# Bounded number of in-flight indirect scatter DMAs on the GpSimd queue when token rows are written to the expert slots

A Trainium2 kernel in raw Bass, reviewed for correctness before it was run.

## The reference

~~~python
import numpy as np
import jax
import jax.numpy as jnp
def _softmax(x, axis=-1):
    return jax.nn.softmax(x, axis=axis)
def _gelu(x):
    return jax.nn.gelu(x, approximate=True)
def _silu(x):
    return jax.nn.silu(x)
def _sigmoid(x):
    return jax.nn.sigmoid(x)
def _layernorm(x, axis=-1, eps=1e-05):
    m = jnp.mean(x, axis=axis, keepdims=True)
    v = jnp.var(x, axis=axis, keepdims=True)
    return (x - m) / jnp.sqrt(v + eps)
def _scatter_add(tgt, idx, src, axis=0):
    return tgt.at[idx].add(src)
def _segment_sum(src, seg, n):
    return jax.ops.segment_sum(src, seg, n)
kernel_name = 'mk_xattn_ffn_d1_seqx_r4_d366f7'
def setup_inputs(seed: int=0):
    np.random.seed(seed)
    _w = jnp.asarray
    def _rec_inputs():
        import jax
        import jax.numpy as jnp
        _rk = jax.random.key(seed)
        x = 0.002226 + 0.9996 * jax.random.normal(jax.random.fold_in(_rk, 1), (2, 1024, 256), jnp.float32)
        _lenS = 1024 - jax.random.randint(jax.random.fold_in(_rk, 7), (2,), 0, max(1, 1024 // 4) + 1, jnp.int32)
        _lenS2 = 77 - jax.random.randint(jax.random.fold_in(_rk, 8), (2,), 0, max(1, 77 // 4) + 1, jnp.int32)
        _ctx_1024P = jax.random.normal(jax.random.fold_in(_rk, 11), (2, 16, 256), jnp.float32)
        _ctx_1024c = jax.random.dirichlet(jax.random.fold_in(_rk, 511), 0.3 * jnp.ones((16,), jnp.float32), (2, 77))
        _ctx_1024t = jnp.einsum('bsk,bkd->bsd', _ctx_1024c, _ctx_1024P)
        _ctx_1024t = _ctx_1024t * jax.lax.rsqrt(jnp.mean(jnp.square(_ctx_1024t)) + 1e-12) * 0.953939
        ctx_1024 = -0.000125008 + 0.999885 * (_ctx_1024t + 0.3 * jax.random.normal(jax.random.fold_in(_rk, 611), (2, 77, 256), jnp.float32))
        return (x, ctx_1024)
    x, ctx_1024 = _rec_inputs()
    def _L0_xattn_setup():
        import jax, jax.numpy as jnp
        import numpy as np
        EPS = 1e-05
        def layer_norm(x, g, b):
            mu = jnp.mean(x, axis=-1, keepdims=True)
            var = jnp.var(x, axis=-1, keepdims=True)
            return (x - mu) * jax.lax.rsqrt(var + EPS) * g + b
        key = jax.random.key(seed)
        ks = jax.random.split(key, 8)
        dim, heads, dim_head = (256, 16, 64)
        inner = heads * dim_head
        b, n, m = (8, 1024, 64)
        s = dim ** (-0.5)
        return {'x': jax.random.normal(ks[0], (b, n, dim), jnp.float32), 'latents': jax.random.normal(ks[1], (b, m, dim), jnp.float32), 'ln_m_g': jnp.ones((dim,), jnp.float32), 'ln_m_b': jnp.zeros((dim,), jnp.float32), 'ln_l_g': jnp.ones((dim,), jnp.float32), 'ln_l_b': jnp.zeros((dim,), jnp.float32), 'Wq': jax.random.normal(ks[2], (dim, inner), jnp.float32) * s, 'Wkv': jax.random.normal(ks[3], (dim, 2 * inner), jnp.float32) * s, 'Wout': jax.random.normal(ks[4], (inner, dim), jnp.float32) * s}
    _L0_xattn_all = _L0_xattn_setup()
    _L0_xattn_in = {k: v for k, v in _L0_xattn_all.items() if k in ('ln_m_g', 'ln_m_b', 'ln_l_g', 'ln_l_b', 'Wq', 'Wkv', 'Wout')}
    del _L0_xattn_all
    def _L0_ffn_setup():
        import jax, jax.numpy as jnp
        import numpy as np
        B, S, D = (2, 512, 256)
        E, G, K = (32, 8, 4)
        H, SH = (512, 512)
        CAP_FACTOR = 1.25
        def _l2norm(v):
            n = jnp.linalg.norm(v, axis=-1, keepdims=True)
            return v / jnp.maximum(n, 1e-12)
        key = jax.random.key(seed)
        ks = jax.random.split(key, 10)
        x = jax.random.normal(ks[0], (B, S, D), jnp.float32)
        group_centroids = jax.random.normal(ks[1], (G, D), jnp.float32) * 0.02
        expert_centroids = jax.random.normal(ks[2], (E, D), jnp.float32) * 0.02
        bias = jnp.zeros((E,), jnp.float32)
        sd_in = 1.0 / np.sqrt(D).astype(np.float32)
        sd_h = 1.0 / np.sqrt(H).astype(np.float32)
        wg = jax.random.normal(ks[3], (E, D, H), jnp.float32) * sd_in
        wu = jax.random.normal(ks[4], (E, D, H), jnp.float32) * sd_in
        wd = jax.random.normal(ks[5], (E, H, D), jnp.float32) * sd_h
        sg = jax.random.normal(ks[6], (D, SH), jnp.float32) * sd_in
        su = jax.random.normal(ks[7], (D, SH), jnp.float32) * sd_in
        sd_w = jax.random.normal(ks[8], (SH, D), jnp.float32) * sd_h
        return dict(x=x, group_centroids=group_centroids, expert_centroids=expert_centroids, bias=bias, wg=wg, wu=wu, wd=wd, sg=sg, su=su, sd=sd_w)
    _L0_ffn_all = _L0_ffn_setup()
    _L0_ffn_in = {k: v for k, v in _L0_ffn_all.items() if k in ('group_centroids', 'expert_centroids', 'bias', 'wg', 'wu', 'wd', 'sg', 'su', 'sd')}
    del _L0_ffn_all
    return {'x': x, 'ctx_1024': ctx_1024, 'L0_xattn_ln_m_g': _L0_xattn_in['ln_m_g'], 'L0_xattn_ln_m_b': _L0_xattn_in['ln_m_b'], 'L0_xattn_ln_l_g': _L0_xattn_in['ln_l_g'], 'L0_xattn_ln_l_b': _L0_xattn_in['ln_l_b'], 'L0_xattn_Wq': _L0_xattn_in['Wq'], 'L0_xattn_Wkv': _L0_xattn_in['Wkv'], 'L0_xattn_Wout': _L0_xattn_in['Wout'], 'L0_ffn_group_centroids': _L0_ffn_in['group_centroids'], 'L0_ffn_expert_centroids': _L0_ffn_in['expert_centroids'], 'L0_ffn_bias': _L0_ffn_in['bias'], 'L0_ffn_wg': _L0_ffn_in['wg'], 'L0_ffn_wu': _L0_ffn_in['wu'], 'L0_ffn_wd': _L0_ffn_in['wd'], 'L0_ffn_sg': _L0_ffn_in['sg'], 'L0_ffn_su': _L0_ffn_in['su'], 'L0_ffn_sd': _L0_ffn_in['sd']}
def reference(x, ctx_1024, L0_xattn_ln_m_g, L0_xattn_ln_m_b, L0_xattn_ln_l_g, L0_xattn_ln_l_b, L0_xattn_Wq, L0_xattn_Wkv, L0_xattn_Wout, L0_ffn_group_centroids, L0_ffn_expert_centroids, L0_ffn_bias, L0_ffn_wg, L0_ffn_wu, L0_ffn_wd, L0_ffn_sg, L0_ffn_su, L0_ffn_sd):
    import jax
    import jax.numpy as jnp
    def _L0_xattn_ref(x, latents, ln_m_g, ln_m_b, ln_l_g, ln_l_b, Wq, Wkv, Wout):
        import jax, jax.numpy as jnp
        import numpy as np
        EPS = 1e-05
        def layer_norm(x, g, b):
            mu = jnp.mean(x, axis=-1, keepdims=True)
            var = jnp.var(x, axis=-1, keepdims=True)
            return (x - mu) * jax.lax.rsqrt(var + EPS) * g + b
        heads, dim_head = (16, 64)
        scale = dim_head ** (-0.5)
        x = layer_norm(x, ln_m_g, ln_m_b)
        lat = layer_norm(latents, ln_l_g, ln_l_b)
        b, m, _ = lat.shape
        q = lat @ Wq
        kv_input = jnp.concatenate([x, lat], axis=1)
        kv = kv_input @ Wkv
        k, v = jnp.split(kv, 2, axis=-1)
        def split_heads(t):
            return t.reshape(t.shape[0], t.shape[1], heads, dim_head).transpose(0, 2, 1, 3)
        q, k, v = (split_heads(q), split_heads(k), split_heads(v))
        dots = jnp.einsum('bhid,bhjd->bhij', q, k) * scale
        attn = jax.nn.softmax(dots, axis=-1)
        out = jnp.einsum('bhij,bhjd->bhid', attn, v)
        out = out.transpose(0, 2, 1, 3).reshape(b, m, heads * dim_head)
        return out @ Wout
    def _L0_ffn_ref(x, group_centroids, expert_centroids, bias, wg, wu, wd, sg, su, sd):
        import jax, jax.numpy as jnp
        import numpy as np
        B, S, D = (2, 512, 256)
        E, G, K = (32, 8, 4)
        H, SH = (512, 512)
        CAP_FACTOR = 1.25
        def _l2norm(v):
            n = jnp.linalg.norm(v, axis=-1, keepdims=True)
            return v / jnp.maximum(n, 1e-12)
        b, s, d = x.shape
        xf = x.reshape(-1, d)
        N = xf.shape[0]
        shared = jax.nn.silu(xf @ sg) * (xf @ su) @ sd
        xn = _l2norm(xf)
        group_scores = xn @ _l2norm(group_centroids).T
        n_top_groups = max(1, G // 2)
        _, top_group_idx = jax.lax.top_k(group_scores, n_top_groups)
        expert_scores = xn @ _l2norm(expert_centroids).T + bias
        expert_to_group = jnp.arange(E) // (E // G)
        sel = jnp.zeros((N, G), xf.dtype).at[jnp.arange(N)[:, None], top_group_idx].set(1.0)
        group_mask = sel[:, expert_to_group]
        masked = expert_scores * group_mask + (1.0 - group_mask) * -1000000000.0
        top_scores, top_idx = jax.lax.top_k(masked, K)
        gates = jax.nn.softmax(top_scores, axis=-1)
        capacity = max(1, int(N / E * K * CAP_FACTOR))
        flat_e = top_idx.reshape(-1)
        flat_g = gates.reshape(-1)
        tok = jnp.repeat(jnp.arange(N), K)
        onehot = jax.nn.one_hot(flat_e, E, dtype=jnp.int32)
        pos = jnp.cumsum(onehot, axis=0)[jnp.arange(N * K), flat_e] - 1
        keep = pos < capacity
        e_s = jnp.where(keep, flat_e, E)
        p_s = jnp.where(keep, pos, 0)
        buf = jnp.zeros((E + 1, capacity, d), xf.dtype).at[e_s, p_s].set(xf[tok])[:E]
        h = jax.nn.silu(jnp.einsum('ecd,edh->ech', buf, wg)) * jnp.einsum('ecd,edh->ech', buf, wu)
        out_e = jnp.einsum('ech,ehd->ecd', h, wd)
        gathered = out_e[flat_e, jnp.minimum(pos, capacity - 1)]
        contrib = gathered * (flat_g * keep.astype(xf.dtype))[:, None]
        routed = jnp.zeros_like(xf).at[tok].add(contrib)
        return (shared + routed).reshape(b, s, d)
    x = x + _L0_xattn_ref(ctx_1024, _layernorm(x, axis=-1), L0_xattn_ln_m_g, L0_xattn_ln_m_b, L0_xattn_ln_l_g, L0_xattn_ln_l_b, L0_xattn_Wq, L0_xattn_Wkv, L0_xattn_Wout)
    x = x + _L0_ffn_ref(_layernorm(x, axis=-1), L0_ffn_group_centroids, L0_ffn_expert_centroids, L0_ffn_bias, L0_ffn_wg, L0_ffn_wu, L0_ffn_wd, L0_ffn_sg, L0_ffn_su, L0_ffn_sd)
    return x
_drawn_inputs = setup_inputs
def setup_inputs(seed=0):
    import zlib
    import numpy as np
    out = dict(_drawn_inputs(seed))
    spreads = {'L0_xattn_ln_m_g': (1.0, 0.2),
     'L0_xattn_ln_m_b': (0.0, 0.1),
     'L0_xattn_ln_l_g': (1.0, 0.2),
     'L0_xattn_ln_l_b': (0.0, 0.1),
     'L0_ffn_bias': (0.0, 0.1)}
    factors = {}
    for name, (base, spread) in spreads.items():
        noise = np.random.default_rng([zlib.crc32(name.encode()), seed]).standard_normal(out[name].shape)
        drawn = base * np.exp(spread * noise) if base else spread * noise
        out[name] = jnp.asarray(drawn.astype(out[name].dtype))
    for name, factor in factors.items():
        out[name] = (out[name] * factor).astype(out[name].dtype)
    return out
~~~

## The kernel before

This version passed the check below.

Parts that the change does not touch are left out, as marked.

~~~python
from contextlib import ExitStack
import concourse.bass as bass
from concourse import mybir
F32 = mybir.dt.float32
F32R = mybir.dt.float32r
I32 = mybir.dt.int32
U32 = mybir.dt.uint32
ALU = mybir.AluOpType
ACT = mybir.ActivationFunctionType
AX = mybir.AxisListType
P = 128
class Chain:
    def __init__(self, eng, sem):
        self.eng, self.sem, self.n = eng, sem, 0
    def done(self, ins):
        self.n += 1
        ins.then_inc(self.sem, 1)
    def wait(self):
        self.eng.wait_ge(self.sem, self.n)
QUADS = 4
KEY_TILES = 9
PROJECT = [("k", 0), ("k", 2), ("k", 1), ("q", 0), ("q", 1)]
LAST_D = QUADS - 1
IN_RING = ("k", "q", "v", "row", "sum", "out")
def attention_plan():
    turn = []
    for d in range(QUADS):
        n, ahead = (d + 1) % QUADS, -int(d == LAST_D)
        prev, behind = (d - 1) % QUADS, int(d == 0)
        b = n // 2
        project = n % 2 == 0
        def nxt(*ev):
            return ev, ahead
        def own(*ev):
            return ev, 0
        def old(*ev):
            return ev, behind
        def values(make, block, kts):
            return [make("av", block, kt) for kt in kts]
        def project_q():
            return [nxt("q", b, n % 2), nxt("hi", "q", b, n % 2, (0, 1))]
        def project_k(i):
            return [nxt("k", b, i), nxt("hi", "k", b, i, (0, 1))]
        q_again, q_low = nxt("hi", "q", b, n % 2, (2, 3)), nxt("lo", "q", b, n % 2)
        k_low = [nxt("lo", "k", b, i) for i in range(3)]
        first_values = values(own, d, (0, 1, 2))
        more_values = values(own, d, (3, 4, 5))
        last_values = values(old, prev, (6, 7, 8))
        own_max = [own("max", d, 1, i) for i in range(4)]
        next_max = [nxt("max", n, 0, i) for i in range(4)]
        out = [old("out", prev, i) for i in range(2)]
        after = {(0, 8): [own("row", d, 1), old("sum", prev)],
                 (1, 1): [],
                 (1, 2): [old("norm", prev), next_max[0]],
                 (1, 3): first_values + [next_max[1]]}
        if project:
            after[0, 0] = [own_max[0]] + project_k(0) + [own_max[1], k_low[0]]
            after[0, 2] = project_k(2) + [own_max[2], k_low[2]]
            after[0, 3] = project_k(1) + [k_low[1]]
            after[0, 5] = project_q() + [q_again] + last_values + [q_low, own_max[3]]
            after[1, 4] = [out[0], next_max[2]]
            after[1, 5] = [nxt("v", b, 0), next_max[3]]
            after[1, 6] = more_values + [nxt("row", n, 0), out[1]]
            after[1, 7] = [nxt("v", b, 1)]
            after[1, 8] = [nxt("v", b, 2)]
        else:
            after[0, 0] = [own_max[0]] + project_q() + [own_max[1]]
            after[0, 3] = [own_max[2]]
            after[0, 5] = [q_again] + last_values + [q_low, own_max[3]]
            after[1, 4] = [out[0], next_max[2]]
            after[1, 6] = [out[1], next_max[3]] + more_values + [nxt("row", n, 0)]
        if d == 2:
            after[1, 1] = [(("w", 0), -1)]
        for h in range(2):
            for kt in range(KEY_TILES):
                turn += [own("st", d, h, kt)] + ([own("add", d, h, kt)] if kt else []) + after.get((h, kt), [])
    before = [("w", 0)]
    for i in (0, 2, 1):
        before += [("k", 0, i), ("hi", "k", 0, i, (0, 1)), ("lo", "k", 0, i)]
    before += [("q", 0, 0), ("hi", "q", 0, 0, (0, 1)), ("hi", "q", 0, 0, (2, 3)), ("v", 0, 0), ("max", 0, 0, 0),
               ("lo", "q", 0, 0), ("v", 0, 1), ("max", 0, 0, 1), ("v", 0, 2), ("max", 0, 0, 2), ("max", 0, 0, 3),
               ("row", 0, 0)]
    before = [(ev, -1) for ev in before]
    assert sorted(map(str, before)) == sorted(str(item) for item in turn if item[1] == -1)
    def stand_in(ev, back):
        if ev[0] == "out" and back == 1:
            return [(("cen", ev[2]), 0)]
        return [(("gap", ev), 0)] if ev[0] in IN_RING else []
    first = [item for ev, back in turn for item in ([(ev, back)] if back < 1 else stand_in(ev, back))]
    final = [item for ev, back in turn for item in ([(ev, back)] if back >= 0 else stand_in(ev, back))]
    end = [item for item in turn if item[1] == 1] + [(("gap", ("pad",)), 1)]
    return before, first, turn, final, end
def xattn_moe(nc, x, ctx_in, ln_m_g, ln_m_b, ln_l_g, ln_l_b, Wq, Wkv, Wout, group_c, expert_c, e_bias,
              wg, wu, wd, sg, su, sd, out):
    B, S, D = x.shape
    CT = ctx_in.shape[1]
    INNER = Wq.shape[1]
    DH = 64
    H = INNER // DH
    HP = H // 2
    DT = D // P
    QT_N = S // P
    NT = B * QT_N
    NTOK = B * S
    KEYS = S + CT
    KT_N = QT_N + 1
    G, E = group_c.shape[0], expert_c.shape[0]
    TOPG, TOPK = G // 2, 4
    PER_G = E // G
    HID = wg.shape[2]
    HT = HID // P
    CAP = max(1, int(NTOK / E * TOPK * 1.25))
    CAP_TILES = [(c, min(P, CAP - c)) for c in range(0, CAP, P)]
    CTL = len(CAP_TILES)
    SLOTS = E * CAP
    RW = D + 16
    TOK, GATES, IDS = D, D + 1, D + 1 + TOPK
    EPS = 1e-5
    GE = G + E
    JOBS_A = B * DT * 2 + DT
    BEFORE, FIRST, TURN, FINAL, END = attention_plan()
    SCORES = [ev for ev, back in TURN if ev[0] == "st"]
    RING, BEFORE_RING, END_RING = ([ev[1] if ev[0] == "gap" else ev for ev, back in events
                                    if ev[0] in IN_RING or ev[0] == "gap"] for events in (TURN, BEFORE, END))
    BACK = dict(TURN)
    JOBS_HP = len(RING)
    JOB0 = JOBS_A + len(BEFORE_RING)
    J_HT = JOB0 + HP * JOBS_HP + len(END_RING)
    assert len(BEFORE_RING) % 2 == len(END_RING) % 2 == 0
    assert DT == 2 and KT_N == KEY_TILES and TOPG == TOPK and B == 2
    J_SHARED = J_HT + NT // 4 * DT
    J_EXPERT = J_SHARED + NT
    assert JOBS_A % 2 == JOBS_HP % 2 == J_SHARED % 2 == J_EXPERT % 2 == 0
    NCHUNK = NTOK // 512
    HI_HP = B * len(PROJECT)
    O_HP = QUADS
    MAX_HP = O_HP * 8
    ST_HP = O_HP * 2 * KT_N
    ADD_HP = O_HP * 2 * (KT_N - 1)
    WPIECES = 4
    xslots = nc.dram_tensor("x_slots", [SLOTS + NTOK * TOPK, RW], F32, kind="Internal").ap()
    acc = nc.dram_tensor("acc_rows", [NTOK + CAP, D], F32, kind="Internal").ap()
    with ExitStack() as stack:
        def sb(name, shape, dt=F32):
            return stack.enter_context(nc.sbuf_tensor(name, shape, dt))
        def sem(name):
            return stack.enter_context(nc.semaphore(name))
        x_sb = sb("x_sb", [P, NT, D])
        ctx_sb = sb("ctx_sb", [CT, B, D])
        kvT = sb("kvT", [P, DT, B * KEYS])
        wout_sb = sb("wout_sb", [P, HP, D])
        ident4 = sb("ident4", [P, 4, P], F32R)
        mask4 = sb("mask4", [P, 4, P])
        W = DT * HID
        R_KV = 2 * DT * B * KEYS
        R_REST = max(6 * W + 2 * HT * 512, B * 4 * (KEYS + 1) + 4 * S + 2 * DT * 2 * P + 2 * P)
        arena_r = sb("arena_r", [P, R_KV + R_REST], F32R)
        arena = sb("arena", [P, max(6 * W + NT * RW + 4 * 512,
                                    2 * KT_N * 512 + B * KT_N * P + DT * 3 * P + 6 * 512)])
        def carver(mem, start=0):
            at = [start]
            def carve(words, pattern=None, **dims):
                at[0] += words
                part = mem[:, at[0] - words:at[0]]
                return part.rearrange(pattern, **dims) if pattern else part
            return carve
        carve = carver(arena_r)
        kvT_hi, kvT_lo = (carve(DT * B * KEYS, "p (k n) -> p k n", k=DT) for _ in range(2))
        k1, k2 = ([[carve(KEYS + 1) for _ in range(2)] for _ in range(B)] for _ in range(2))
        q1, q2 = ([carve(S) for _ in range(2)] for _ in range(2))
        w_hi, w_lo = (carve(DT * 2 * P, "p (k c n) -> p k c n", k=DT, c=2) for _ in range(2))
        neg = [carve(P) for _ in range(2)]
        carve = carver(arena)
        probsT = carve(2 * KT_N * 512, "p (a k n) -> p a k n", a=2, k=KT_N)
        vals = carve(B * KT_N * P, "p (b k n) -> p b k n", b=B, k=KT_N)
        w_hp = carve(DT * 3 * P, "p (k c n) -> p k c n", k=DT, c=3)
        oT, rinv = (carve(512) for _ in range(2))
        R_SUM = 2 * KT_N * 512 + B * KT_N * P + DT * 3 * P + 2 * 512
        rowsum = carve(4 * 512, "p (a h n) -> p a h n", a=2, h=2)
        carve = carver(arena_r)
        ws_hi, ws_lo = [None, carve(3 * W)], [None, carve(3 * W)]
        xe_hi, xe_lo = (carve(DT * CAP, "p (k n) -> p k n", k=DT) for _ in range(2))
        carve = carver(arena_r, R_KV)
        ws_hi[0], ws_lo[0] = carve(3 * W), carve(3 * W)
        hid_hi, hid_lo = (carve(HT * 512, "p (k n) -> p k n", k=HT) for _ in range(2))
        carve = carver(arena)
        w_raw = [carve(3 * W) for _ in range(2)]
        xg, y_sb = ([carve(CTL * n, "p (c n) -> p c n", c=CTL) for _ in range(2)] for n in (RW, D))
        carve = carver(arena, 6 * W + NT * RW)
        silu, hid32 = ([carve(512) for _ in range(2)] for _ in range(2))
        hT, hT_hi, hT_lo = kvT[:, :, 0:NTOK], kvT_hi[:, :, 0:NTOK], kvT_lo[:, :, 0:NTOK]
        def gate_up(w, i):
            return w[:, i * W:(i + 1) * W].rearrange("p (k n) -> p k n", k=DT)
        def down_of(w):
            return w[:, 2 * W:3 * W].rearrange("p (k n) -> p k n", k=HT)
        carve = carver(arena, 6 * W)
        z_sb = carve(NT * D, "p (t d) -> p t d", t=NT)
        carve = carver(arena, 6 * W)
        h_row = carve(NT * RW, "p (t d) -> p t d", t=NT)
        h_sb = h_row[:, :, 0:D]
        zc_sb = arena[0:CT, 0:B * D].rearrange("p (t d) -> p t d", t=B)
        flat_kv = kvT[:, :, :].rearrange("p k n -> p (k n)")
        onehot, picked = (flat_kv[:, i * NT * TOPK * E:(i + 1) * NT * TOPK * E]
                          .rearrange("p (t k e) -> p t k e", t=NT, k=TOPK) for i in range(2))
        ident = sb("ident", [P, P])
        lower = sb("lower", [P, P])
        ones = sb("ones", [P, P])
        FP = 64
        FJ = CAP // FP
        assert FJ * FP == CAP
        fill = arena[0:FP, R_SUM:R_SUM + FJ * RW].rearrange("p (j d) -> p j d", j=FJ)
        gb = sb("gb", [P, 4, DT])
        eps = sb("eps", [P, 1])
        bias_bc = sb("bias_bc", [P, E])
        cen = sb("cen", [GE, D])
        cstat = sb("cstat", [GE, 4])
        cT = sb("cT", [P, DT, GE])
        stats = sb("stats", [P, NT, 6])
        mv = sb("mv", [P, NT + B, 2])
        cstats = sb("cstats", [CT, B, 6])
        std = sb("std", [P, NT + B])
        rstd = sb("rstd", [P, NT + B])
        ssq = sb("ssq", [P, NT])
        rnorm = sb("rnorm", [P, NT])
        sq_junk = sb("sq_junk", [P, D])
        carve = carver(arena, 6 * W + NT * RW + 4 * 512)
        sc = carve(NT * GE, "p (t g) -> p t g", t=NT)
        masked, chosen, before = (carve(NT * E, "p (t e) -> p t e", t=NT) for _ in range(3))
        gmask = carve(NT * G, "p (t g) -> p t g", t=NT)
        top8 = sb("top8", [P, NT, 8])
        top8i = sb("top8i", [P, NT, 8], U32)
        topf = sb("topf", [P, NT, TOPK])
        posk = sb("posk", [P, NT, TOPK])
        keep = sb("keep", [P, NT, TOPK])
        dropslot = sb("dropslot", [P, NT, TOPK])
        slot = sb("slot", [P, NT, TOPK], I32)
        ids = sb("ids", [P, 2, CTL], I32)
        slot_gate = sb("slot_gate", [P, 2, CTL])
        picks = sb("picks", [P, CTL, TOPK])
        gate = sb("gate", [P, NT, TOPK])
        gsum = sb("gsum", [P, NT])
        iota_e = sb("iota_e", [P, E])
        ROWK = [slice(0, DH), slice(DH, P)]
        OTHER = [slice(DH, P), slice(0, DH)]
        MROW = [slice(DH, DH + 4), slice(0, 4)]
        K2ROWS = [DH + 4, P]
        ps_m = stack.enter_context(nc.psum_tensor("ps_m", [P, 3, 512], F32))
        ps_st = stack.enter_context(nc.psum_tensor("ps_st", [P, 2, 512], F32))
        ps_o = stack.enter_context(nc.psum_tensor("ps_o", [P, 512], F32))
        ps_t = [stack.enter_context(nc.psum_tensor(f"ps_t{i}", [P, 512], F32)) for i in range(2)]
        scores_m = ps_m[:, :, :].rearrange("p a n -> p (a n)")
        ey_bank = (ps_o, ps_m[:, 2, :])
        x_in, small_in, wout_in, w_in = (sem(n) for n in ("x_in", "small_in", "wout_in", "w_in"))
        init_out, xslots_out, final_out = (sem(n) for n in ("init_out", "xslots_out", "final_out"))
        ew_in = [sem(f"ew_in{i}") for i in range(2)]
        rows_in = [sem(f"rows_in{i}") for i in range(2)]
        acc_in, add_out = sem("acc_in"), sem("add_out")
        ids_done, picked_up = sem("ids_done"), sem("picked_up")
        first_copies = sem("first_copies")
        copies_in = [sem(f"copies_in{i}") for i in range(B)]
        dve_seq, act_seq, pool_seq = (sem(n) for n in ("dve_seq", "act_seq", "pool_seq"))
        pool_step = sem("pool_step")
        added = sem("added")
        consts, pair_consts = (sem(n) for n in ("consts", "pair_consts"))
        job_ready = [sem(f"job_ready{i}") for i in range(2)]
        job_free = [sem(f"job_free{i}") for i in range(2)]
# ... lines 267 to 309 left out
        def _(sp):
# ... lines 311 to 342 left out
                        jn, more = own_job(ev, turn)
                        job_filled(sp, jn, more)
                        load_pair(hp + 1)
            attend(BEFORE, -1)
            attend(FIRST, 0)
            with sp.Fori(1, HP - 1) as turn:
                attend(TURN, turn)
            attend(FINAL, HP - 1)
            def load_weights(slot, gate, up, down):
                for i, w in enumerate((gate, up, down)):
                    sp.dma_start(w_raw[slot][:, i * W:(i + 1) * W].rearrange("p (k n) -> p k n", n=w.shape[-1]),
                                 w).then_inc(ew_in[slot], 16)
            def of_expert(w, e):
                return w[bass.ds(e, 1)].rearrange("o (k p) n -> p (o k) n", p=P)
            job_done(sp, J_HT - 2)
            job_done(sp, J_HT - 1)
            load_weights(0, *(w.rearrange("(k p) n -> p k n", p=P) for w in (sg, su, sd)))
            load_weights(1, *(of_expert(w, 0) for w in (wg, wu, wd)))
            for c in range(NCHUNK):
                for i in (2, 3):
                    job_done(sp, J_SHARED + i, c * 2)
                sp.dma_start(acc[c * 512:(c + 1) * 512, :].rearrange("(t p) d -> p t d", p=P),
                             x_sb[:, c * 4:c * 4 + 4, :]).then_inc(acc_in, 16)
            sp.wait_ge(xslots_out, 16 * NT * TOPK)
            def feed(par, turn, weights):
                e = turn * 2 + par
                if weights:
                    sp.wait_ge(w_lo_done, e * WPIECES)
                    load_weights((par + 1) % 2, *(of_expert(w, e) for w in (wg, wu, wd)))
                sp.wait_ge(job_ready[1], (J_EXPERT // 2 - 2 + 1) + e)
                sp.wait_ge(ids_done, e * 2 + 2)
                sp.dma_start(xg[par][:, 0:CTL - 1, :],
                             xslots[bass.ds(e * CAP, (CTL - 1) * P), :].rearrange("(c p) d -> p c d", p=P))\
                  .then_inc(rows_in[par], 16)
                lo, rows = CAP_TILES[-1]
                sp.dma_start(xg[par][0:rows, CTL - 1, :], xslots[bass.ds(e * CAP + lo, rows), :])\
                  .then_inc(rows_in[par], 16)
            feed(0, 0, False)
            feed(1, 0, True)
            with sp.Fori(1, E // 2) as i:
                feed(0, i, True)
                feed(1, i, True)
            sp.wait_ge(add_out, 16 * CTL * E)
            for b in range(B):
                sp.dma_start(out[b], acc[b * S:(b + 1) * S, :]).then_inc(final_out, 16)
            sp.wait_ge(final_out, 16 * B)
        @block.gpsimd
        def _(pool):
            seq = Chain(pool, pool_seq)
            seq.done(pool.memset(fill[:, :, :], 0.0))
            seq.done(pool.memset(ident[:, :], 0.0))
            seq.done(pool.memset(lower[:, :], 1.0))
            seq.done(pool.memset(ones[:, :], 1.0))
            seq.done(pool.memset(eps[:, :], EPS))
            seq.wait()
            seq.done(pool.affine_select(out=ident[:, :], in_=ident[:, :], compare_op=ALU.not_equal, fill=1.0,
                                        base=0, pattern=[[-1, P]], channel_multiplier=1))
            seq.done(pool.affine_select(out=lower[:, :], in_=lower[:, :], compare_op=ALU.is_gt, fill=0.0,
                                        base=0, pattern=[[1, P]], channel_multiplier=-1))
            seq.done(pool.iota(iota_e[:, :], pattern=[[1, E]], base=0, channel_multiplier=0,
                               allow_small_or_imprecise_dtypes=True))
            seq.done(pool.iota(fill[:, :, TOK], pattern=[[FP, FJ]], base=NTOK, channel_multiplier=1,
                               allow_small_or_imprecise_dtypes=True))
            seq.done(pool.iota(dropslot[:, :, :], pattern=[[P * TOPK, NT], [1, TOPK]], base=SLOTS,
                               channel_multiplier=TOPK, allow_small_or_imprecise_dtypes=True))
            seq.wait()
            pool.sem_inc(consts, 2)
            seq.done(pool.memset(mask4[:, :, :], 0.0))
            seq.wait()
            for base in (0, -DH):
                seq.done(pool.affine_select(out=mask4[:, :, :], in_=mask4[:, :, :], compare_op=ALU.not_equal,
                                            fill=1.0, base=base, pattern=[[-1, 4], [0, P]], channel_multiplier=1))
                seq.wait()
            seq.done(pool.tensor_copy(ident4[:, :, :], ident[:, :].unsqueeze(1).broadcast_to([P, 4, P])))
            for part, value in [
                    (part.bitcast(F32), value) for h in range(2)
                    for part, value in [(neg[h], 0.0), (q2[h][OTHER[h], :], 0.0)]
                    + [pv for b in range(B) for pv in ((k1[b][h][:, KEYS:KEYS + 1], 0.0), (k2[b][h][OTHER[h], :], 0.0),
                                                       (k2[b][h][MROW[h], :], 1.0))]]:
                seq.done(pool.memset(part, value))
                seq.wait()
            pool.sem_inc(pair_consts, 1)
            pool.wait_ge(kv_ready, 1)
            for k in range(DT):
                pool.wait_ge(kv_hi, DT + k + 1)
                pool.tensor_tensor(kvT_lo[:, k, KEYS:], kvT[:, k, KEYS:], kvT_hi[:, k, KEYS:].bitcast(F32),
                                   ALU.subtract).then_inc(kv_split[1], 1)
            pool.sem_inc(ysb_free, 2)
            def attend(events, turn):
                for ev, back in events:
                    hp = turn - back
                    if ev[0] == "k" and ev[2] == 1 and events is BEFORE:
                        pool.wait_ge(pair_hi, 3)
                        pool.sem_inc(pool_step, 1)
                        for h in range(2):
                            pool.dma_start(k2[0][h][ROWK[h], 0:KEYS], k1[0][h][ROWK[h], 0:KEYS])\
                                .then_inc(first_copies, 16)
                    if ev[0] == "add":
                        _, d, h, kt = ev
                        rows = P if kt < QT_N else CT
                        pool.wait_ge(exp_done, exp_of(hp, d, h, kt))
                        acc = rowsum[0:rows, d % 2, h, :]
                        if kt > 1:
                            pool.wait_ge(added, add_of(hp, d, h, kt - 1))
                        pool.tensor_tensor(acc, probsT[0:rows, h, 0, :] if kt == 1 else acc, probsT[0:rows, h, kt, :],
                                           ALU.add).then_inc(added, 1)
                    if ev[0] == "norm":
                        job_done(pool, *job_of(("sum", ev[1]), turn, back))
                        pool.wait_ge(o_free, hp * O_HP + ev[1] + 2)
                        pool.tensor_tensor(oT[:, :], oT[:, :], rinv[:, :], ALU.mult).then_inc(o_normed, 1)
            attend(BEFORE, -1)
            pool.wait_ge(init_out, 32 * FJ)
            attend(FIRST, 0)
            with pool.Fori(1, HP - 1) as turn:
                attend(TURN, turn)
            attend(FINAL, HP - 1)
            attend(END, HP)
            for piece in range(WPIECES):
                c = slice(piece * 3 * W // WPIECES, (piece + 1) * 3 * W // WPIECES)
                pool.wait_ge(w_hi_done, piece + 1)
                pool.tensor_tensor(ws_lo[0][:, c], w_raw[0][:, c], ws_hi[0][:, c].bitcast(F32),
                                   ALU.subtract).then_inc(w_lo_done, 1)
            pool.wait_ge(slots_ready, 1)
            for t in range(NT):
                for k in range(TOPK):
                    pool.indirect_dma_start(
                        out=xslots[:, :],
                        out_offset=bass.IndirectOffsetOnAxis(ap=slot[:, t, k:k + 1].bitcast(U32), axis=0),
                        in_=h_row[:, t, :], in_offset=None).then_inc(xslots_out, 16)
            pool.wait_ge(acc_in, 16 * NCHUNK)
            def add(par, turn):
                e = turn * 2 + par
                pool.wait_ge(ysb_ready, e * CTL + CTL + 2)
                pool.sem_inc(pool_step, 1)
                for c, (_, rows) in enumerate(CAP_TILES):
                    pool.indirect_dma_start(
                        out=acc[:, :], in_=y_sb[par][0:rows, c, :], in_offset=None, compute_op=ALU.add,
                        out_offset=bass.IndirectOffsetOnAxis(ap=ids[0:rows, par, c:c + 1].bitcast(U32), axis=0))\
                        .then_inc(add_out, 16)
                pool.wait_ge(add_out, (e + 1) * 16 * CTL)
                pool.sem_inc(ysb_free, 1)
            with pool.Fori(0, E // 2) as i:
                add(0, i)
                add(1, i)
        @block.tensor
        def _(pe):
            pe.wait_ge(consts, 2)
            j = 0
            for b in range(B):
                pe.wait_ge(z_ready, b + 1)
                for k in range(DT):
                    for half in range(2):
                        bank_free(pe, j)
                        for i in range(4):
                            mm = pe.transpose(ps_t[j % 2][:, i * P:(i + 1) * P],
                                              z_sb[:, b * QT_N + half * 4 + i, k * P:(k + 1) * P], ident[:, :])
                        mm.then_inc(job_ready[j % 2], 1)
                        j += 1
            pe.wait_ge(z_ready, B + 1)
            for k in range(DT):
                bank_free(pe, j)
                for b in range(B):
                    mm = pe.transpose(ps_t[j % 2][:, b * P:b * P + CT], zc_sb[:, b, k * P:(k + 1) * P],
                                      ident[0:CT, 0:CT])
                mm.then_inc(job_ready[j % 2], 1)
                j += 1
            assert j == JOBS_A
            job_done(pe, j - 2)
            job_done(pe, j - 1)
            def product(ps, pairs):
                for n, (a, m) in enumerate(pairs):
                    mm = pe.matmul(ps, a, m, start=(n == 0), stop=(n == len(pairs) - 1))
                return mm
            def split_pairs(a_hi, a_lo, m_hi, m_lo):
                return [(a_hi, m_hi), (a_hi, m_lo), (a_lo, m_hi)]
            pe.wait_ge(pair_consts, 1)
            pe.wait_ge(wout_in, 16)
            def attend(events, turn):
                for ev, back in events:
                    kind, a = ev[0], ev[1]
                    hp = turn - back
                    if is_job(ev):
                        jn, more = own_job(ev, turn)
                        bank = ps_t[jn % 2]
                        bank_free(pe, jn, more)
                    if kind in "kq":
                        if ev == ("k", 0, 0):
                            pe.wait_ge(w_split, hp + 1)
                        if ev == ("k", a, 0):
                            pe.wait_ge(kv_split[a], DT)
                        lo, w = ((0, 512), (512, 512), (S, CT))[ev[2]]
                        lo += a * KEYS
                        c = int(kind == "k")
                        if w == CT:
                            pairs = [(w_hp[:, k, c, :], kvT[:, k, lo:lo + w]) for k in range(DT)]
                        else:
                            pairs = [p for k in range(DT)
                                     for p in split_pairs(w_hi[:, k, c, :], w_lo[:, k, c, :],
                                                          kvT_hi[:, k, lo:lo + w], kvT_lo[:, k, lo:lo + w])]
                        product(bank[:, 0:w], pairs).then_inc(job_ready[jn % 2], 1)
                    if kind == "v":
                        for s_, t in enumerate(((0, 1, 2, 3), (4, 5, 6, 7), (8,))[ev[2]]):
                            rows = P if t < QT_N else CT
                            lo = a * KEYS + t * P
                            mm = product(bank[0:rows, s_ * P:(s_ + 1) * P],
                                         [(kvT[:, k, lo:lo + rows], w_hp[:, k, 2, :]) for k in range(DT)])
                        mm.then_inc(job_ready[jn % 2], 1)
                    if kind == "max":
                        _, d, h, i = ev
                        b = d // 2
                        if h == 0 and i == 0:
                            pe.wait_ge(pair_hi, hp * HI_HP + b * 5 + 4 + d % 2)
                            if d % 2 == 0:
                                for job in last_on_bank(job_of(("k", b, i_), turn, back) for i_ in range(3)):
                                    job_done(pe, *job)
                        pe.wait_ge(max_done, hp * MAX_HP + d * 8 + h * 4 + i + 1)
                        c = d % 2 * 512 + i * P
                        for lo, w in ((0, 512), (512, 512), (S, CT + 1)):
                            mm = pe.matmul(scores_m[:, lo:lo + w], q1[h][:, c:c + P], k1[b][h][:, lo:lo + w],
                                           start=True, stop=True)
                        mm.then_inc(max_ready, 1)
                    if kind == "row":
                        _, d, h = ev
                        pe.wait_ge(max_done, hp * MAX_HP + d * 8 + h * 4 + 4 + 1)
                        pe.matmul(bank[:, :], neg[h], ident4[:, :, :].rearrange("p a n -> p (a n)"),
                                  start=True, stop=True).then_inc(job_ready[jn % 2], 1)
                    if kind == "st":
                        _, d, h, kt = ev
                        b, c = d // 2, d % 2 * 512
                        n = SCORES.index(ev)
                        rows = P if kt < QT_N else CT
                        r = slice(kt * P, kt * P + rows)
                        kr = slice(0, K2ROWS[h])
                        if (h, kt) == (0, 0):
                            if d % 2 == 0:
                                if b == 0 and events is FIRST:
                                    pe.wait_ge(first_copies, 32)
                                else:
                                    pe.wait_ge(copies_in[b], hp * 32 + 32 * b)
                            job_done(pe, *job_of(("q", b, d % 2), turn, back))
                        pe.wait_ge(exp_done, hp * ST_HP + n + 1)
                        pe.matmul(ps_st[0:rows, n % 2, :], k1[b][h][:, r], q1[h][:, c:c + 512],
                                  start=True, stop=False)
                        if kt == 0:
                            job_done(pe, *job_of(("row", d, h), turn, back))
                        pe.matmul(ps_st[0:rows, n % 2, :], k2[b][h][kr, r], q2[h][kr, c:c + 512],
                                  start=False, stop=True).then_inc(st_ready, 1)
                    if kind == "av":
                        _, d, kt = ev
                        if kt == 0:
                            pe.wait_ge(o_free, hp * O_HP + d + 1)
# ... lines 594 to 729 left out
        def _(dve):
# ... lines 731 to 914 left out
            def top4(src, width):
# ... lines 916 to 920 left out
                seq.wait()
                seq.done(dve.tensor_copy(topf[:, :, :], top8i[:, :, 0:TOPK]))
                seq.wait()
            def hot(dst, width):
                seq.done(dve.tensor_tensor(dst, topf[:, :, :].unsqueeze(3).broadcast_to([P, NT, TOPK, width]),
                                           iota_e[:, 0:width].unsqueeze(1).unsqueeze(1)
                                           .broadcast_to([P, NT, TOPK, width]), ALU.is_equal))
                seq.wait()
            dve.wait_ge(consts, 2)
# ... lines 930 to 944 left out
            top4(masked, E)
            seq.done(dve.tensor_tensor(keep[:, :, :], top8[:, :, 0:TOPK], top8[:, :, 0:1].broadcast_to([P, NT, TOPK]),
                                       ALU.subtract))
            seq.wait()
# ... lines 949 to 963 left out
            seq.done(dve.tensor_tensor(gate[:, :, :], posk[:, :, :],
                                       gsum[:, :].unsqueeze(2).broadcast_to([P, NT, TOPK]), ALU.mult))
            seq.wait()
            dve.wait_ge(pos_ready, 1)
            seq.done(dve.tensor_tensor(picked[:, :, :, :], onehot[:, :, :, :],
                                       ps_o[:, :].rearrange("p (t e) -> p t e", t=NT).unsqueeze(2)
                                       .broadcast_to([P, NT, TOPK, E]), ALU.mult))
            seq.wait()
            seq.done(dve.tensor_reduce(posk[:, :, :], picked[:, :, :, :], AX.X, ALU.add))
            seq.wait()
            seq.done(dve.tensor_scalar(keep[:, :, :], posk[:, :, :], float(CAP), None, ALU.is_lt))
            seq.done(dve.tensor_copy(h_row[:, :, IDS:IDS + TOPK], topf[:, :, :]))
            seq.done(dve.tensor_scalar(h_row[:, :, TOK], dropslot[:, :, 0], -float(SLOTS), 1.0 / TOPK, ALU.add, ALU.mult))
            seq.wait()
            seq.done(dve.tensor_scalar(topf[:, :, :], topf[:, :, :], float(CAP), None, ALU.mult))
# ... lines 979 to 987 left out
            seq.wait()
            seq.done(dve.tensor_copy(h_row[:, :, GATES:GATES + TOPK], gate[:, :, :]))
            seq.wait()
            dve.sem_inc(slots_ready, 1)
# ... lines 992 to 1019 left out
            def slot_gates(par, turn):
# ... lines 1021 to 1023 left out
                dve.tensor_copy(ids[:, par, 0:CTL], xg[par][:, :, TOK]).then_inc(ids_done, 1)
                dve.scalar_tensor_tensor(picks[:, :, :], xg[par][:, :, IDS:IDS + TOPK], iota_e[:, bass.ds(e, 1)],
                                         xg[par][:, :, GATES:GATES + TOPK], ALU.is_equal, ALU.mult)\
                   .then_inc(picked_up, 1)
                dve.wait_ge(picked_up, e + 1)
# ... lines 1029 to 1210 left out
_INS = ['x', 'ctx_1024', 'L0_xattn_ln_m_g', 'L0_xattn_ln_m_b', 'L0_xattn_ln_l_g', 'L0_xattn_ln_l_b', 'L0_xattn_Wq',
        'L0_xattn_Wkv', 'L0_xattn_Wout', 'L0_ffn_group_centroids', 'L0_ffn_expert_centroids', 'L0_ffn_bias',
        'L0_ffn_wg', 'L0_ffn_wu', 'L0_ffn_wd', 'L0_ffn_sg', 'L0_ffn_su', 'L0_ffn_sd']
def kernel(**inputs):
# ... lines 1215 to 1220 left out
    for name in _INS:
        a = _np.ascontiguousarray(inputs[name])
        arrays[f"in_{name}_dram"] = a
        args.append(nc.dram_tensor(f"in_{name}_dram", a.shape, _mybir.dt.from_np(a.dtype), kind="ExternalInput").ap())
    out = nc.dram_tensor("out_0_dram", inputs['x'].shape, F32, kind="ExternalOutput").ap()
# ... lines 1226 to 1229 left out
~~~

## The change

The dispatch phase scatters every token row into its expert slots with NT * TOPK = 64 indirect DMAs from GpSimd, which were previously issued back to back. The new version keeps at most AHEAD = 4 of them outstanding: before scatter n it waits until the shared completion semaphore shows n - 3 scatters' worth of increments. This limits the pressure on the software descriptor queue while keeping several transfers overlapped. The final wait on SP for all 64 scatters stays as it was.

~~~diff
--- before.py
+++ after.py
@@ -137,8 +137,9 @@
     MAX_HP = O_HP * 8
     ST_HP = O_HP * 2 * KT_N
     ADD_HP = O_HP * 2 * (KT_N - 1)
     WPIECES = 4
+    AHEAD = 4
     xslots = nc.dram_tensor("x_slots", [SLOTS + NTOK * TOPK, RW], F32, kind="Internal").ap()
     acc = nc.dram_tensor("acc_rows", [NTOK + CAP, D], F32, kind="Internal").ap()
     with ExitStack() as stack:
         def sb(name, shape, dt=F32):
@@ -464,8 +465,10 @@
                                    ALU.subtract).then_inc(w_lo_done, 1)
             pool.wait_ge(slots_ready, 1)
             for t in range(NT):
                 for k in range(TOPK):
+                    if t * TOPK + k >= AHEAD:
+                        pool.wait_ge(xslots_out, 16 * (t * TOPK + k - AHEAD + 1))
                     pool.indirect_dma_start(
                         out=xslots[:, :],
                         out_offset=bass.IndirectOffsetOnAxis(ap=slot[:, t, k:k + 1].bitcast(U32), axis=0),
                         in_=h_row[:, t, :], in_offset=None).then_inc(xslots_out, 16)
~~~

## The check

The check is the build for the chip, then a run in the instruction-level simulator with its race detector on. The run must end, and the outputs must be finite and agree with the reference within bounds. The ways it can end:

A. it passes
B. a data race: two accesses to the same memory (SBUF, PSUM or DRAM) that nothing orders, a PSUM bank conflict among them
C. a semaphore race: a wait that different increments can meet, or an increment or clear that is not ordered with a wait and can change what the wait sees
D. deadlock or hang: instructions wait on each other for ever, whether the build finds the cycle, the simulator stops, or the run times out
E. NaN or inf turns up in an output or on the way
F. wrong values: finite, but they differ from the reference by more than the check allows
G. a read of memory that was never written or still holds another tile's data, or an access out of bounds
H. the build refuses the kernel: no space, an operand or instruction that the hardware rules do not allow, or a check of the builder such as low-precision accumulation
I. the chip stops the program with an error

## The review, before the run

The change touches only GpSimd's scatter loop and the semaphore `xslots_out`. The constants are B = 2, S = 1024, NT = 16 and TOPK = 4, so there are 64 scatters. Each ends in `.then_inc(xslots_out, 16)`, for a total of 1024.

**Waits against increments on `xslots_out` (the doubtful place).** The new line is `pool.wait_ge(xslots_out, 16 * (t * TOPK + k - AHEAD + 1))`.
- At n = 4 it asks for 16, while scatters 0, 1, 2 and 3 have all been issued with nothing waited for. Up to 64 increments are outstanding.
- The value 16 can be met by scatter 0 alone, by scatter 2 alone, or by a mix of engine completions from all four.
- At n = 5 it asks for 32 with up to 80 issued. The previous wait did not establish which scatter had finished, so the ambiguity carries on through n = 63, which asks for 960 of 1008 issued.
- Nothing orders these completions. Each DMA's 16 is a count of separately finishing engines. The Trainium skill's page "DMA: Bandwidth & Descriptors" says that two in-flight DMAs sharing one semaphore can satisfy a wait meant for the first, and asks for one semaphore per in-flight slot. Being issued from one GpSimd queue does not order the completions.

In the code shown, the waits on DMA semaphores take a total at which every issued increment is needed:
- `sp.wait_ge(xslots_out, 16 * NT * TOPK)` takes all 64.
- `pool.wait_ge(add_out, (e + 1) * 16 * CTL)` takes everything issued through that expert.
- `pool.wait_ge(acc_in, 16 * NCHUNK)` takes all chunks.
- Overlapping streams get their own semaphores: `rows_in[par]`, `ew_in[slot]`, `copies_in[b]` and `first_copies`.

The new wait is the only visible one that asks for less than what may already be in flight. A detector that follows which increments release a wait should report it, even though no data depends on that wait.

**Deadlock.** Scatter n waits for 16(n - 3), and 16n increments are already promised by issued DMAs. Every wait can be met, the largest being 960 of 1008. The scatters depend only on `slots_ready`, which DVE has already given. SP's `acc` loads and first weight loads do not wait for GpSimd's scatters here. This is safe.

**Data in `xslots`.** The old version already had all 64 scatters in flight at once and passed. Kept entries have distinct slots, and dropped entries go to `dropslot` rows beyond SLOTS. Fewer in flight adds no conflict. SP's reads in `feed` still follow the full wait for 1024.

**Sources `h_row` and `slot`.** They are final before `dve.sem_inc(slots_ready, 1)`. The loop now runs longer, but the full wait precedes SP's first write into `xg`. The `xg` carve starts at 6 * W, the same place as `h_row`, so this reuse stays covered. `y_sb`, which also overlaps, is filled only after rows have been loaded.

**Fill of `x_slots`.** `pool.wait_ge(init_out, 32 * FJ)` stands earlier in GpSimd's program and is unchanged.

**Expert accumulation.** `add` runs after the loop on the same engine. Its semaphores are separate and its counts are unchanged.

**Build rules.** `t * TOPK + k` is a Python integer, so each wait uses an immediate. 60 more waits allocate no memory and add no semaphore.

**Numerics.** No value, address or operation changes, so NaN or wrong values could come only from missing order. The full wait before consumption rules that out.

The least trusted place is the partial wait on one semaphore shared by four or more unordered DMA completions. If the detector treated completions on one queue as FIFO, the version would pass. The separate semaphores used for overlapping SP transfers elsewhere in the kernel speak against relying on that.

A 0.24, B 0.03, C 0.67, D 0.02, E 0.005, F 0.01, G 0.005, H 0.015, I 0.005

Forecast: C

## The result

The version failed with a semaphore race.

~~~text
SemaphoreRace: Pool (I-1199) waits for semaphore $105 xslots_out >= 16, which can be met by Pool (I-1187) (incremented it to 16) and also by Pool (I-1196) (incremented it to 64): on hardware the wait may pass after either.
~~~

## The repair

A later version passed the same check. Against the failing version:

~~~diff
--- before.py
+++ after.py
@@ -132,19 +132,18 @@
     J_EXPERT = J_SHARED + NT
     assert JOBS_A % 2 == JOBS_HP % 2 == J_SHARED % 2 == J_EXPERT % 2 == 0
     NCHUNK = NTOK // 512
     HI_HP = B * len(PROJECT)
     O_HP = QUADS
     MAX_HP = O_HP * 8
     ST_HP = O_HP * 2 * KT_N
     ADD_HP = O_HP * 2 * (KT_N - 1)
     WPIECES = 4
-    AHEAD = 4
     xslots = nc.dram_tensor("x_slots", [SLOTS + NTOK * TOPK, RW], F32, kind="Internal").ap()
     acc = nc.dram_tensor("acc_rows", [NTOK + CAP, D], F32, kind="Internal").ap()
     with ExitStack() as stack:
         def sb(name, shape, dt=F32):
             return stack.enter_context(nc.sbuf_tensor(name, shape, dt))
         def sem(name):
             return stack.enter_context(nc.semaphore(name))
         x_sb = sb("x_sb", [P, NT, D])
         ctx_sb = sb("ctx_sb", [CT, B, D])
@@ -246,19 +245,20 @@
         MROW = [slice(DH, DH + 4), slice(0, 4)]
         K2ROWS = [DH + 4, P]
         ps_m = stack.enter_context(nc.psum_tensor("ps_m", [P, 3, 512], F32))
         ps_st = stack.enter_context(nc.psum_tensor("ps_st", [P, 2, 512], F32))
         ps_o = stack.enter_context(nc.psum_tensor("ps_o", [P, 512], F32))
         ps_t = [stack.enter_context(nc.psum_tensor(f"ps_t{i}", [P, 512], F32)) for i in range(2)]
         scores_m = ps_m[:, :, :].rearrange("p a n -> p (a n)")
         ey_bank = (ps_o, ps_m[:, 2, :])
         x_in, small_in, wout_in, w_in = (sem(n) for n in ("x_in", "small_in", "wout_in", "w_in"))
-        init_out, xslots_out, final_out = (sem(n) for n in ("init_out", "xslots_out", "final_out"))
+        init_out, final_out = (sem(n) for n in ("init_out", "final_out"))
+        tile_out = [sem(f"tile_out{i}") for i in range(2)]
         ew_in = [sem(f"ew_in{i}") for i in range(2)]
         rows_in = [sem(f"rows_in{i}") for i in range(2)]
         acc_in, add_out = sem("acc_in"), sem("add_out")
         ids_done, picked_up = sem("ids_done"), sem("picked_up")
         first_copies = sem("first_copies")
         copies_in = [sem(f"copies_in{i}") for i in range(B)]
         dve_seq, act_seq, pool_seq = (sem(n) for n in ("dve_seq", "act_seq", "pool_seq"))
         pool_step = sem("pool_step")
         added = sem("added")
@@ -358,19 +358,20 @@
             job_done(sp, J_HT - 2)
             job_done(sp, J_HT - 1)
             load_weights(0, *(w.rearrange("(k p) n -> p k n", p=P) for w in (sg, su, sd)))
             load_weights(1, *(of_expert(w, 0) for w in (wg, wu, wd)))
             for c in range(NCHUNK):
                 for i in (2, 3):
                     job_done(sp, J_SHARED + i, c * 2)
                 sp.dma_start(acc[c * 512:(c + 1) * 512, :].rearrange("(t p) d -> p t d", p=P),
                              x_sb[:, c * 4:c * 4 + 4, :]).then_inc(acc_in, 16)
-            sp.wait_ge(xslots_out, 16 * NT * TOPK)
+            for rows_out in tile_out:
+                sp.wait_ge(rows_out, 16 * TOPK * NT // 2)
             def feed(par, turn, weights):
                 e = turn * 2 + par
                 if weights:
                     sp.wait_ge(w_lo_done, e * WPIECES)
                     load_weights((par + 1) % 2, *(of_expert(w, e) for w in (wg, wu, wd)))
                 sp.wait_ge(job_ready[1], (J_EXPERT // 2 - 2 + 1) + e)
                 sp.wait_ge(ids_done, e * 2 + 2)
                 sp.dma_start(xg[par][:, 0:CTL - 1, :],
                              xslots[bass.ds(e * CAP, (CTL - 1) * P), :].rearrange("(c p) d -> p c d", p=P))\
@@ -459,25 +460,26 @@
             attend(FINAL, HP - 1)
             attend(END, HP)
             for piece in range(WPIECES):
                 c = slice(piece * 3 * W // WPIECES, (piece + 1) * 3 * W // WPIECES)
                 pool.wait_ge(w_hi_done, piece + 1)
                 pool.tensor_tensor(ws_lo[0][:, c], w_raw[0][:, c], ws_hi[0][:, c].bitcast(F32),
                                    ALU.subtract).then_inc(w_lo_done, 1)
             pool.wait_ge(slots_ready, 1)
             for t in range(NT):
+                rows_out = tile_out[t % 2]
+                if t > 1:
+                    pool.wait_ge(rows_out, 16 * TOPK * (t // 2))
                 for k in range(TOPK):
-                    if t * TOPK + k >= AHEAD:
-                        pool.wait_ge(xslots_out, 16 * (t * TOPK + k - AHEAD + 1))
                     pool.indirect_dma_start(
                         out=xslots[:, :],
                         out_offset=bass.IndirectOffsetOnAxis(ap=slot[:, t, k:k + 1].bitcast(U32), axis=0),
-                        in_=h_row[:, t, :], in_offset=None).then_inc(xslots_out, 16)
+                        in_=h_row[:, t, :], in_offset=None).then_inc(rows_out, 16)
             pool.wait_ge(acc_in, 16 * NCHUNK)
             def add(par, turn):
                 e = turn * 2 + par
                 pool.wait_ge(ysb_ready, e * CTL + CTL + 2)
                 pool.sem_inc(pool_step, 1)
                 for c, (_, rows) in enumerate(CAP_TILES):
                     pool.indirect_dma_start(
                         out=acc[:, :], in_=y_sb[par][0:rows, c, :], in_offset=None, compute_op=ALU.add,
                         out_offset=bass.IndirectOffsetOnAxis(ap=ids[0:rows, par, c:c + 1].bitcast(U32), axis=0))\
~~~

## Which parts matter

Each of these was run through the same check:

- the repair without its part at lines 141 to 141 (from `AHEAD = 4`) of the failing version: passed the check

## Why

The fault is the new line `pool.wait_ge(xslots_out, 16 * (t * TOPK + k - AHEAD + 1))` together with the single semaphore that every scatter increments with `.then_inc(xslots_out, 16)`.

Write n for `t * TOPK + k`. The first wait is at n = 4, and it is the only one in the loop that asks for 16. Four scatters, n = 0 to 3, have then been issued with no wait between them. They add 4 * 16 = 64 to `xslots_out`.

The message gives exactly this arithmetic. The wait `xslots_out >= 16` can be met by the increment that brings the semaphore to 16 and also by the one that brings it to 64. The bound needs at least one of the four scatters to have finished, but a count of 16 out of a possible 64 names no scatter and need not be the whole count of any one. Nothing in the code orders the four completions.

The later waits have the same shape. At n = 5 the wait asks for 32 with 80 issued, and at n = 63 it asks for 960 with 1008 issued. The tool reported only the first, so whether it would report each of the others is not shown.

In the earlier version the only wait on this semaphore in the code shown was `sp.wait_ge(xslots_out, 16 * NT * TOPK)`. It asks for 1024, which is every increment issued, and that version passed.

The repair replaces the semaphore with `tile_out = [sem(f"tile_out{i}") for i in range(2)]`, chosen by `tile_out[t % 2]`, and waits once per tile:

- At t = 2, `pool.wait_ge(rows_out, 16 * TOPK * (t // 2))` asks `tile_out[0]` for 64. Only tile 0 has used that semaphore, with four scatters, so 64 is everything issued on it.
- At t = 3 the same holds for `tile_out[1]` and tile 1.
- At t = 4 it asks for 128, which is tiles 0 and 2 together, again everything issued.
- At t = 15 it asks for 16 * 4 * 7 = 448, the total of the seven earlier odd tiles.

Each wait therefore needs every outstanding increment on its semaphore and cannot be met by a subset. While one tile waits, the previous tile's scatters may remain in flight on the other semaphore, so overlap is still allowed. This is a cure: the wait now proves that named scatters have ended. The bound itself changes, to at most eight scatters in flight, against an intended four.

SP's loop over `tile_out` asks each semaphore for `16 * TOPK * NT // 2` = 512, which is eight tiles of four scatters. It takes the place of the full wait for 1024. The new declaration of the semaphores and the changed `.then_inc(rows_out, 16)` are part of the same replacement.

Removing `AHEAD = 4` has no part in the cure. The repair without that removal also passed, since the constant is then unused.

The other repair parts were not run separately. A form with one semaphore, waiting for `16 * n` once every four scatters, would also ask for the full total each time. It would drain the queue at each wait, and it is not run.

## On a chip

On a chip the wait can pass before scatter 0 has finished, because the 16 can be made up of engine completions from several scatters; the Trainium skill's page "DMA: Bandwidth & Descriptors" describes this for DMAs that share a semaphore. By the code shown, no data depends on this wait, since SP still waits for all 1024 before it reads `xslots`, so the only harm that code supports is that the intended bound on unfinished scatters may not be kept. Whether exceeding that bound hurts on hardware is not shown.

## The review in hindsight

The review was right. The deciding step was counting what was issued against what was asked: "At n = 4 it asks for 16, while scatters 0, 1, 2 and 3 have all been issued with nothing waited for." Those are the numbers 16 and 64 in the message.

It then compared the new wait with the other DMA waits, such as `sp.wait_ge(xslots_out, 16 * NT * TOPK)`, and saw that those take every issued increment. It also closed the data side separately: SP's full wait stands before any read of `xslots`. That kept the forecast on a semaphore race and away from a data race or wrong values.

The remaining doubt, whether completions on one GpSimd queue count as ordered, was stated openly. The run answers it: the checker does not treat them as ordered.

## What to carry to other kernels

When a change adds a wait that limits how many DMAs are in flight, compare the value waited for with the total that may already have been issued on that semaphore. If it is smaller and nothing orders those completions, different ones can meet it, even when all the DMAs come from one queue and no data depends on the wait. Split the stream over several semaphores, so that each wait asks for everything issued on its own semaphore while the others keep running; two semaphores alternating by tile passed here.
